# A change to a kernel

A Trainium2 kernel in Tile for eight cores. Each change is traced through the code before it is run; then its result is given, and at the end why.

## The inputs

From the reference program:

~~~python
kernel_name = 'mk_prb_d1_jaxref_r4_c24616'
~~~

The reference program's inputs, by name, type and shape, before any split over the cores:

~~~text
L0_attn_x: bfloat16 [4, 2048, 512]
L0_attn_mu_r: bfloat16 [512]
L0_attn_mu_k: bfloat16 [512]
L0_attn_mu_v: bfloat16 [512]
L0_attn_wkv_w: bfloat16 [512]
L0_attn_wkv_u: bfloat16 [512]
L0_attn_Wr: bfloat16 [512, 512]
L0_attn_Wk: bfloat16 [512, 512]
L0_attn_Wv: bfloat16 [512, 512]
L0_attn_Wo: bfloat16 [512, 512]
L0_ffn_W1: bfloat16 [2048, 512]
L0_ffn_W2: bfloat16 [512, 2048]
L0_ffn_W3: bfloat16 [2048, 512]
~~~

## The kernel

This version passes the check below.

~~~python
import numpy as np
import concourse.bass as bass
from concourse import mybir
from concourse.replica_groups import get_cc_xor_peer_info
F32 = mybir.dt.float32
BF = mybir.dt.bfloat16
AF = mybir.ActivationFunctionType
ALU = mybir.AluOpType
AX = mybir.AxisListType
ET = mybir.EngineType
T = 1024
HT = 512
GROUPS = [list(range(8))]
def input_shard_spec():
    return {
        "L0_attn_x": (("core_a", "core_b"), None, None),
        "L0_ffn_W2": (("core_a", "core_b", "hbm"), None),
    }
def _hadamard(n):
    h = np.array([[1.0]])
    while h.shape[0] < n:
        h = np.block([[h, h], [h, -h]])
    return h
def kernel(tc, ins, outs):
    import ml_dtypes
    nc = tc.nc
    V, S, G, PE = nc.vector, nc.scalar, nc.gpsimd, nc.tensor
    out = outs[0][:, :, :].flatten_outer_dims()
    x = ins["L0_attn_x"][:, :, :].flatten_outer_dims()
    bf = ml_dtypes.bfloat16
    ident_d = nc.inline_tensor(np.eye(128).astype(bf), name="ident_c")
    had_d = nc.inline_tensor(_hadamard(128).astype(bf), name="had_c")
    mask_d = nc.inline_tensor(np.array([[i % 2] * 128 for i in range(8)], np.float32), name="mask_c")
    fix = tc.sbuf_pool(name="fix", bufs=1)
    psum = tc.psum_pool(name="ps", bufs=1)
    with fix as fp, psum as pp, tc.manual_schedule(engines={ET.Activation, ET.DVE, ET.PE, ET.Pool, ET.SP}):
        def bank(name, shape=None, dt=F32):
            return pp.tile(shape or [128, 512], dt, name=name, tag="ps", bufs=6)
        def obank(name):
            return pp.tile([128, 512], F32, name=name, tag="o", bufs=2)
        w1t = fp.tile([128, 4, 2048], BF, name="w1t")
        w3t = fp.tile([128, 4, 2048], BF, name="w3t")
        w2all = fp.tile([128, 8, 1024], BF, name="w2all")
        wot = fp.tile([128, 4, 512], BF, name="wot")
        xa = fp.tile([128, 4, HT], BF, name="xa")
        xa1 = fp.tile([128, 4, 4, 128], BF, name="xa1")
        kf = fp.tile([128, 4, T], F32, name="kf")
        vb = fp.tile([128, 4, T], BF, name="vb")
        rs = fp.tile([128, 4, T], BF, name="rs")
        ident = fp.tile([128, 128], BF, name="ident")
        st = fp.tile([128, 12], F32, name="st")
        stall = fp.tile([128, 9, 12], F32, name="stall")
        init = fp.tile([128, 12], F32, name="init")
        wv_ = fp.tile([128, 4], BF, name="wv_")
        uv_ = fp.tile([128, 4], BF, name="uv_")
        weff = fp.tile([128, 4], F32, name="weff")
        uh = fp.tile([128, 4], F32, name="uh")
        nweff = fp.tile([128, 4], F32, name="nweff")
        mixr = [fp.tile([128, 2 * (T + 2)], BF, name=f"mixr{h}") for h in range(2)]
        wrt = fp.tile([128, 4, 512], BF, name="wrt")
        hid = {}
        pend = []
        bg = []
        def flush():
            while pend:
                pend.pop(0)()
        credit = [0.0]
        def fill(budget):
            credit[0] += budget
            while bg and credit[0] >= bg[0][0] / 2:
                c, f = bg.pop(0)
                f()
                credit[0] -= c
            if not bg:
                credit[0] = 0.0
        def mm(b, w, hf, i, c0=0, c1=4):
            for c in range(c0, c1):
                PE.matmul(b[:], w[:, c, i * 128 : (i + 1) * 128], xa[:, c, :], start=c == 0, stop=c == 3)
        def silu(g):
            sg = fp.tile([128, HT], BF, name="sg", tag="sg", bufs=3)
            S.activation(out=sg[:], in_=g[:], func=AF.Silu)
            return sg
        def mul(hf, i, sg, u, pool):
            h = (pool or fp).tile([128, HT], BF, name="hid", tag=f"hid{hf}", bufs=16)
            V.tensor_tensor(out=h[:], in0=sg[:], in1=u[:], op=ALU.mult)
            hid[hf, i] = h
        def up(hf, i, pool=None, banks=bank):
            g, u = banks("g"), banks("u")
            mm(g, w1t, hf, i)
            mm(u, w3t, hf, i)
            sg = silu(g)
            flush()
            pend.append(lambda: mul(hf, i, sg, u, pool))
        V.memset(stall[:, 0, 0:4], -1e38)
        V.memset(stall[:, 0, 4:8], 1.0)
        V.memset(stall[:, 0, 8:12], 0.0)
        p1 = tc.sbuf_pool(name="p1", bufs=1)
        with p1 as p:
            xt = p.tile([128, 8, 512], BF, name="xt")
            xt0 = p.tile([128, 2, 512], BF, name="xt0")
            nc.sync.dma_start(out=xt0[:], in_=x.rearrange("(h n p) f -> n p h f", p=128, h=2)[0])
            nc.sync.dma_start(out=ident[:], in_=ident_d[:, :])
            wtile = p.tile([128, 512], BF, name="wtile")
            G.memset(wtile[:], 1.0 / 512.0)
            xprev = p.tile([128, 4], BF, name="xprev")
            mask = p.tile([128, 1], F32, name="mask")
            had = p.tile([128, 128], BF, name="had")
            iota = p.tile([128, T], F32, name="iota")
            wkt = p.tile([128, 4, 512], BF, name="wkt")
            wvt = p.tile([128, 4, 512], BF, name="wvt")
            w2s = p.tile([128, 16, 64], BF, name="w2s")
            w2raw = p.tile([128, 16, 64], BF, name="w2raw")
            mus = p.tile([128, 3, 4], BF, name="mus")
            muf = p.tile([128, 3, 4], F32, name="muf")
            pid = nc.partition_id()
            half = pid % 2
            S.preload_act_table_set("natural_log_exp_and_others")
            base = half * T
            def load_x(c, eng):
                eng.dma_start(
                    out=xt[:, 2 * c : 2 * c + 2, :],
                    in_=x[bass.ds(base + c * 256, 256), :].rearrange("(n p) f -> p n f", p=128),
                )
            S.dma_start(out=xt[:, 1, :], in_=x[bass.ds(base + 128, 128), :])
            load_x(1, S)
            S.dma_start(out=wv_[:], in_=ins["L0_attn_wkv_w"][:].rearrange("(k p) -> p k", p=128))
            G.dma_start(out=xprev[:], in_=x[bass.ds(half * (T - 1), 1), :].rearrange("o (c p) -> p (o c)", p=128))
            G.dma_start(out=mask[:], in_=mask_d[bass.ds(pid, 1), :].rearrange("o p -> p o"))
            for m, nm in enumerate(("L0_attn_mu_k", "L0_attn_mu_v", "L0_attn_mu_r")):
                G.dma_start(out=mus[:, m, :], in_=ins[nm][:].rearrange("(k p) -> p k", p=128))
            def load_ffn(c, a=0, b=512):
                sl = slice(c * 512 + a, c * 512 + b)
                nc.sync.dma_start_transpose(out=w1t[:, :, sl], in_=ins["L0_ffn_W1"][sl, :])
                nc.sync.dma_start_transpose(out=w3t[:, :, sl], in_=ins["L0_ffn_W3"][sl, :])
            load_ffn(0, 0, 256)
            load_x(2, nc.sync)
            load_ffn(0, 256, 512)
            load_x(3, nc.sync)
            nc.sync.dma_start_transpose(out=wkt[:], in_=ins["L0_attn_Wk"][:, :])
            nc.sync.dma_start_transpose(out=w2raw[:], in_=ins["L0_ffn_W2"][:, :])
            nc.sync.dma_start_transpose(out=wvt[:], in_=ins["L0_attn_Wv"][:, :])
            G.dma_start(out=had[:], in_=had_d[:, :])
            G.dma_start(out=uv_[:], in_=ins["L0_attn_wkv_u"][:].rearrange("(k p) -> p k", p=128))
            load_ffn(1)
            stt = p.tile([128, 8, 6], F32, name="stt")
            mv = p.tile([128, 8, 2], F32, name="mv")
            rstd = p.tile([128, 8], F32, name="rstd")
            xb = p.tile([128, 4, T + 2], BF, name="xb")
            mhalf = p.tile([128, 2], F32, name="mhalf")
            G.memset(mhalf[:], -0.5)
            gen_iota = lambda: G.iota(iota[:], pattern=[[-1, T]], base=T - 1, channel_multiplier=0, allow_small_or_imprecise_dtypes=True)
            pts = {}
            epst = p.tile([128, 1], F32, name="epst")
            V.memset(epst[:], 1e-5)
            def rsqrt_act(o_, v_, eps):
                S.activation(out=o_, in_=v_, func=AF.Ln, bias=eps)
                S.activation(out=o_, in_=o_, func=AF.Exp, scale=-0.5)
            def ln_stat(g):
                s2 = slice(2 * g, 2 * g + 2)
                for n in range(2 * g, 2 * g + 2):
                    V.bn_stats(out=stt[:, n, :], in_=xt[:, n, :])
                for n in range(2 * g, 2 * g + 2):
                    V.bn_aggr(out=mv[:, n, :], in_=stt[:, n, :])
                if g < 2:
                    rsqrt_act(rstd[:, s2], mv[:, s2, 1], epst[:])
                else:
                    G.tensor_scalar(out=rstd[:, s2], in0=mv[:, s2, 1], scalar1=1e-5, scalar2=None, op0=ALU.add)
                    G.tensor_tensor(out=rstd[:, s2], in0=rstd[:, s2], in1=mhalf[:], op=ALU.pow)
            def ln_norm(g):
                for n in range(2 * g, 2 * g + 2):
                    V.tensor_scalar(out=xt[:, n, :], in0=xt[:, n, :], scalar1=mv[:, n, 0:1], scalar2=rstd[:, n : n + 1], op0=ALU.subtract, op1=ALU.mult)
            def x1(a, b):
                return xa1[:, a // 128 : b // 128, :, :].rearrange("p n c t -> p c n t")
            def t4(v):
                return v.rearrange("p c (n t) -> p c n t", t=128)
            def ln_tp(g):
                n0 = 2 * (g - 2)
                nc.sync.dma_start_transpose(
                    out=xa1[:, n0 : n0 + 2, :, :].rearrange("p n c t -> p (n c) t"),
                    in_=xt[:, 2 * g : 2 * g + 2, :].rearrange("p n f -> p (n f)"),
                )
            def shift(g):
                o_ = g * 256 + 1
                V.tensor_copy(out=t4(xb[:, :, o_ : o_ + 256]), in_=x1((g - 2) * 256, (g - 1) * 256))
            xd = p.tile([128, 4], F32, name="xd")
            xd2 = p.tile([128, 4], BF, name="xd2")
            mp_ = p.tile([128, 2], F32, name="mp_")
            rp_ = p.tile([128, 1], F32, name="rp_")
            zt = [p.tile([128, T], F32, name=f"z{j}") for j in range(4)]
            wb = bank("warm")
            def warm(k):
                for _ in range(k):
                    PE.matmul(wb[:], wtile[:, 0:128], wtile[:], start=True, stop=True)
            def xin(n):
                return xt0[:, bass.ds(half, 1), :].rearrange("p o f -> p (o f)") if n == 0 else xt[:, n, :]
            def t_stat(n):
                V.bn_stats(out=stt[:, n, :], in_=xin(n))
                V.bn_aggr(out=mv[:, n, :], in_=stt[:, n, :])
            def t_rs(n):
                rsqrt_act(rstd[:, n : n + 1], mv[:, n, 1:2], epst[:])
            def t_norm(n):
                V.tensor_scalar(out=xt[:, n, :], in0=xin(n), scalar1=mv[:, n, 0:1], scalar2=rstd[:, n : n + 1], op0=ALU.subtract, op1=ALU.mult)
            def t_tp(n):
                pt = (obank if n < 2 else bank)("pt")[:, 0:256].bitcast(BF).rearrange("p (c t) -> p c t", c=4)
                for c in range(4):
                    PE.transpose(pt[:, c, :], xt[:, n, c * 128 : (c + 1) * 128], ident[:])
                pts[n] = pt
            def t_evac(n):
                S.copy(out=xa[:, :, n * 128 : (n + 1) * 128], in_=pts[n][:])
            def t_shift(n):
                V.tensor_copy(out=xb[:, :, n * 128 + 1 : n * 128 + 129], in_=pts[n][:])
            def mmt(b, w, i, t0, t1):
                for c in range(4):
                    PE.matmul(b[:, t0:t1], w[:, c, i * 128 : (i + 1) * 128], xa[:, c, t0:t1], start=c == 0, stop=c == 3)
            pv = bank("pv")
            def prev_mean():
                for c in range(4):
                    PE.matmul(pv[:, 0:1], wtile[:, 0:128], xprev[:, c : c + 1], start=c == 0, stop=c == 3)
                V.tensor_scalar(out=xd[:], in0=xprev[:], scalar1=pv[:, 0:1], scalar2=None, op0=ALU.subtract)
                G.tensor_tensor(out=xd2[:], in0=xd[:], in1=xd[:], op=ALU.mult)
            def prev_var():
                for c in range(4):
                    PE.matmul(pv[:, 8:9], wtile[:, 0:128], xd2[:, c : c + 1], start=c == 0, stop=c == 3)
                V.tensor_scalar(out=mp_[:, 1:2], in0=pv[:, 8:9], scalar1=1e-5, scalar2=None, op0=ALU.add)
                G.tensor_tensor(out=rp_[:], in0=mp_[:, 1:2], in1=mhalf[:, 0:1], op=ALU.pow)
                G.tensor_tensor(out=rp_[:], in0=rp_[:], in1=mask[:], op=ALU.mult)
            warm(10)
            t_stat(0)
            t_rs(0)
            t_stat(1)
            t_rs(1)
            t_norm(0)
            t_tp(0)
            t_evac(0)
            t_norm(1)
            prev_mean()
            gen_iota()
            t_stat(2)
            warm(2)
            t_tp(1)
            t_evac(1)
            t_rs(2)
            t_stat(3)
            gs = [bank("g") for _ in range(2)]
            us = [bank("u") for _ in range(2)]
            t_norm(2)
            mmt(gs[0], w1t, 0, 0, 128)
            mmt(gs[1], w1t, 1, 0, 128)
            mmt(gs[0], w1t, 0, 128, 256)
            mmt(gs[1], w1t, 1, 128, 256)
            prev_var()
            mmt(us[0], w3t, 0, 0, 128)
            t_tp(2)
            t_rs(3)
            t_evac(2)
            t_norm(3)
            S.activation(out=nweff[:], in_=wv_[:], func=AF.Exp)
            G.tensor_scalar(out=weff[:], in0=nweff[:], scalar1=-1.0, scalar2=None, op0=ALU.mult)
            G.tensor_copy(out=muf[:], in_=mus[:])
            mmt(us[1], w3t, 1, 0, 128)
            mmt(us[0], w3t, 0, 128, 256)
            t_tp(3)
            t_evac(3)
            S.preload_act_table_set("silu_and_others")
            mmt(us[1], w3t, 1, 128, 256)
            for n in range(4):
                t_shift(n)
            V.tensor_scalar(out=xb[:, :, 0:1], in0=xd[:].rearrange("p (c o) -> p c o", o=1), scalar1=rp_[:, 0:1], scalar2=None, op0=ALU.mult)
            mmt(gs[0], w1t, 0, 256, 384)
            mmt(gs[1], w1t, 1, 256, 384)
            mmt(us[0], w3t, 0, 256, 384)
            mmt(gs[0], w1t, 0, 384, 512)
            mmt(gs[1], w1t, 1, 384, 512)
            G.tensor_scalar(out=zt[2][:], in0=iota[:], scalar1=weff[:, 2:3], scalar2=None, op0=ALU.mult)
            dd = [p.tile([128, 4, HT], BF, name=f"dd{h}") for h in range(2)]
            def diff(hf, a=0, b=HT):
                sl = slice(hf * HT + a, hf * HT + b)
                o_, i_ = dd[hf][:, :, a:b], xb[:, :, sl]
                V.tensor_tensor(out=t4(o_), in0=x1(a, b) if hf else t4(xa[:, :, a:b]), in1=t4(i_), op=ALU.subtract)
            def mix_mul(m, hf, eng, dst=None):
                t = dst if dst is not None else p.tile([128, 4, HT], BF, name="mixt", tag="mixt", bufs=3)
                for c in range(4):
                    if eng is S:
                        S.activation(out=t[:, c, :], in_=dd[hf][:, c, :], func=AF.Copy, scale=muf[:, m, c : c + 1])
                    else:
                        eng.tensor_scalar(out=t[:, c, :], in0=dd[hf][:, c, :], scalar1=muf[:, m, c : c + 1], scalar2=None, op0=ALU.mult)
                return t
            def mix_add(t, hf, eng):
                eng.tensor_tensor(out=t[:], in0=t[:], in1=xb[:, :, hf * HT : (hf + 1) * HT], op=ALU.add)
            def add_c(t, hf, cs):
                for c in cs:
                    G.tensor_tensor(out=t[:, c, :], in0=t[:, c, :], in1=xb[:, c, hf * HT : (hf + 1) * HT], op=ALU.add)
            def proj(t, w, dst, hf):
                for j in range(4):
                    b = bank("pb")
                    for c in range(4):
                        PE.matmul(b[:], w[:, c, j * 128 : (j + 1) * 128], t[:, c, :], start=c == 0, stop=c == 3)
                    S.copy(out=dst[:, j, hf * HT : (hf + 1) * HT], in_=b[:])
            nmx = p.tile([128, 4], F32, name="nmx")
            nm2 = p.tile([128, 8], F32, name="nm2")
            et = [xt[:, 2 * j : 2 * j + 2, :].rearrange("p n f -> p (n f)") for j in range(4)]
            def zadd(j, hf):
                sl = slice(hf * HT, (hf + 1) * HT)
                if j < 2:
                    V.scalar_tensor_tensor(out=zt[j][:, sl], in0=iota[:, sl], scalar=weff[:, j : j + 1], in1=kf[:, j, sl], op0=ALU.mult, op1=ALU.add)
                else:
                    G.tensor_tensor(out=zt[j][:, sl], in0=zt[j][:, sl], in1=kf[:, j, sl], op=ALU.add)
            def zred(j, hf):
                sl = slice(hf * HT, (hf + 1) * HT)
                V.tensor_reduce(out=nm2[:, 2 * j + hf : 2 * j + hf + 1], in_=zt[j][:, sl], axis=AX.X, op=ALU.max, negate=True)
            mr = [m_[:, 0:2048].rearrange("p (c t) -> p c t", c=4) for m_ in mixr]
            mmt(us[0], w3t, 0, 384, 512)
            mmt(us[1], w3t, 1, 256, 512)
            diff(0)
            mk0 = mix_mul(0, 0, V)
            mix_add(mk0, 0, V)
            for i in range(2):
                sg = silu(gs[i])
                pend.append(lambda i=i, sg=sg: mul(0, i, sg, us[i], None))
            g2, u2 = bank("g"), bank("u")
            mm(g2, w1t, 0, 2)
            mm(u2, w3t, 0, 2)
            sg2 = silu(g2)
            g3, u3 = obank("g"), obank("u")
            mm(g3, w1t, 0, 3)
            mm(u3, w3t, 0, 3)
            mv0 = mix_mul(1, 0, S)
            sg3 = silu(g3)
            flush()
            mul(0, 2, sg2, u2, None)
            add_c(mv0, 0, (0, 1))
            ln_stat(2)
            add_c(mv0, 0, (2,))
            ln_stat(3)
            add_c(mv0, 0, (3,))
            mul(0, 3, sg3, u3, None)
            ln_norm(2)
            ln_norm(3)
            G.tensor_scalar(out=zt[3][:], in0=iota[:], scalar1=weff[:, 3:4], scalar2=None, op0=ALU.mult)
            proj(mk0, wkt, kf, 0)
            ln_tp(2)
            ln_tp(3)
            for c in range(2, 4):
                load_ffn(c)
            nc.sync.dma_start_transpose(out=wrt[:], in_=ins["L0_attn_Wr"][:, :])
            nc.sync.dma_start_transpose(out=wot[:], in_=ins["L0_attn_Wo"][:, :])
            up(0, 4)
            flush()
            shift(2)
            diff(1, 0, 256)
            shift(3)
            diff(1, 256, 512)
            ta = p.tile([128, 16, 64], F32, name="ta")
            tb = p.tile([128, 16, 64], F32, name="tb")
            for q in range(2):
                b = bank("wb")
                PE.matmul(b[:], had[:], w2raw[:, 8 * q : 8 * q + 8, :].rearrange("p a d -> p (a d)"), start=True, stop=True)
                S.activation(out=ta[:, 8 * q : 8 * q + 8, :].rearrange("p a d -> p (a d)"), in_=b[:], func=AF.Copy, scale=float(1.0 / np.sqrt(2048.0)))
            bfly = []
            src, dst = ta, tb
            for lv, h in enumerate((1, 2, 4, 8)):
                d_ = w2s if lv == 3 else dst
                sv = src[:].rearrange("p (g z h) d -> p g z (h d)", z=2, h=h)
                dv = d_[:].rearrange("p (g z h) d -> p g z (h d)", z=2, h=h)
                for o_, op in ((0, ALU.add), (1, ALU.subtract)):
                    bfly.append((dv[:, :, o_, :], sv[:, :, 0, :], sv[:, :, 1, :], op))
                src, dst = d_, src
            def butterfly(k):
                for _ in range(k):
                    o_, a_, b_, op = bfly.pop(0)
                    G.tensor_tensor(out=o_, in0=a_, in1=b_, op=op)
            for j in (2, 3):
                zadd(j, 0)
            butterfly(4)
            mk1 = p.tile([128, 4, HT], BF, name="mixt", tag="mixt", bufs=3)
            for c in range(4):
                V.tensor_scalar(out=mk1[:, c, :], in0=dd[1][:, c, :], scalar1=muf[:, 0, c : c + 1], scalar2=None, op0=ALU.mult)
                V.tensor_tensor(out=mk1[:, c, :], in0=mk1[:, c, :], in1=xb[:, c, HT : 2 * HT], op=ALU.add)
            proj(mv0, wvt, vb, 0)
            up(0, 5)
            mv1 = mix_mul(1, 1, S)
            zadd(0, 0)
            zred(0, 0)
            for c in range(4):
                V.tensor_tensor(out=mv1[:, c, :], in0=mv1[:, c, :], in1=xb[:, c, HT : 2 * HT], op=ALU.add)
            proj(mk1, wkt, kf, 1)
            zadd(1, 0)
            zred(1, 0)
            S.preload_act_table_set("exp_and_others")
            proj(mv1, wvt, vb, 1)
            for j in (2, 3):
                zadd(j, 1)
            butterfly(4)
            for j in range(4):
                if j < 2:
                    zadd(j, 1)
                else:
                    zred(j, 0)
                zred(j, 1)
                V.tensor_tensor(out=nmx[:, j : j + 1], in0=nm2[:, 2 * j : 2 * j + 1], in1=nm2[:, 2 * j + 1 : 2 * j + 2], op=ALU.min)
                S.activation(out=et[j], in_=zt[j][:], func=AF.Exp, bias=nmx[:, j : j + 1], accum_out=st[:, 4 + j : 5 + j])
            V.tensor_scalar(out=st[:, 0:4], in0=nmx[:], scalar1=-1.0, scalar2=None, op0=ALU.mult)
            for j in range(4):
                V.scalar_tensor_tensor(out=et[j], in0=et[j], scalar=1.0, in1=vb[:, j, :], op0=ALU.mult, op1=ALU.mult, accum_out=st[:, 8 + j : 9 + j])
            S.preload_act_table_set("silu_and_others")
            up(0, 6)
            up(0, 7)
            flush()
            mix_mul(2, 0, V, mr[0])
            up(0, 8, banks=obank)
            mix_mul(2, 1, S, mr[1])
            flush()
            V.tensor_scalar(out=uh[:], in0=uv_[:], scalar1=0.5, scalar2=None, op0=ALU.mult)
            mix_add(mr[1], 1, V)
            with tc.collective(replica_groups=GROUPS, shared_outs=[stall[:]], sems=1) as cc:
                inc = cc.remote_dma_broadcast_einops(stall[:, 1:9, :], st[:], remote_sem=cc.sems[0], repeat="R p f -> S p R f")
                cc.wait_inc(cc.sems[0], inc, acquire=[stall[:]])
            with tc.collective(replica_groups=GROUPS, shared_outs=[w2all[:]], sems=1) as cc:
                inc = cc.remote_dma_broadcast_einops(w2all[:], w2s[:].rearrange("p a d -> p (a d)"), remote_sem=cc.sems[0], repeat="R p f -> S p R f")
                cc.wait_inc(cc.sems[0], inc, acquire=[w2all[:]])
            mix_add(mr[0], 0, G)
        slot = half * pid
        p2 = tc.sbuf_pool(name="p2", bufs=1, reuse_waits="tile")
        with p2 as p:
            w2v = w2all[:].rearrange("p r (a d) -> p r a d", d=64)
            PT = [p.tile([128, T + 1], F32, name=f"P{j}") for j in range(4)]
            AT = [p.tile([128, T], F32, name=f"A{j}") for j in range(4)]
            EB = [p.tile([128, T], BF, name=f"E{j}") for j in range(4)]
            AA = [mixr[j // 2][:, (j % 2) * (T + 2) : (j % 2) * (T + 2) + T + 1] for j in range(4)]
            xr = p.tile([128, 8, 512], BF, name="xr")
            o1 = [p.tile([128, 512], F32, name=f"o1_{n}") for n in range(4)]
            def upq(q, i):
                b = bank("gu")
                bv = b[:].rearrange("p (n t) -> p n t", t=128)
                for k, w in enumerate((w1t, w3t)):
                    for c in range(4):
                        PE.matmul(bv[:, 2 * k : 2 * k + 2, :], w[:, c, i * 128 : (i + 1) * 128], xa1[:, 2 * q : 2 * q + 2, c, :], start=c == 0, stop=c == 3)
                sg = fp.tile([128, HT], BF, name="sg", tag="sg", bufs=3)
                S.activation(out=sg[:, 0:256], in_=b[:, 0:256], func=AF.Silu)
                flush()
                def mulq():
                    h = p.tile([128, 256], BF, name="hidq", tag="hidq", bufs=32)
                    V.tensor_tensor(out=h[:], in0=sg[:, 0:256], in1=b[:, 256:512], op=ALU.mult)
                    hid[q + 1, i] = h
                pend.append(mulq)
            def ffn_mm(o, n, stop, c0=0, c1=512):
                hf, q = (0, n) if n < 4 else ((n - 2) // 2, n % 2)
                for i in range(16):
                    PE.matmul(o[:, c0:c1], hid[hf, i][:, q * 128 : (q + 1) * 128], w2v[:, c0 // 64 : c1 // 64, i, :], start=i == 0, stop=stop and i == 15)
            def wo_mm(o, n, start, c0=0, c1=512):
                for j in range(4):
                    PE.matmul(o[:, c0:c1], rs[:, j, n * 128 : (n + 1) * 128], wot[:, j, c0:c1], start=start and j == 0, stop=j == 3)
            pieces = [(n, 0, 512) for n in range(6)] + [(6, 0, 256), (6, 256, 512), (7, 0, 256), (7, 256, 384), (7, 384, 512)]
            gath = [nc.dram_tensor(f"gath{k}", [7, 128, 512], BF)[:, :, :] for k in range(6)]
            tail = [kf[:, j, :].bitcast(BF)[:, 0:1792].rearrange("p (r f) -> r p f", r=7) for j in range(4)]
            gath += tail[0:3] + [tail[3][:, :, 0:128], tail[3][:, :, 128:256]]
            obs = {}
            def down0(n):
                o = bank("o")
                ffn_mm(o, n, True)
                pend.append(lambda: V.tensor_tensor(out=o1[n][:], in0=o[:], in1=xr[:, n, :], op=ALU.add))
            def finish(k):
                n, c0, c1 = pieces[k]
                o = (bank if n < 2 else obank)("o")
                if n < 4:
                    wo_mm(o, n, True)
                    res = o1[n][:]
                else:
                    res = xr[:, n, c0:c1]
                    ffn_mm(o, n, False, c0, c1)
                    wo_mm(o, n, False, c0, c1)
                ob = p.tile([128, 512], BF, name="ob", tag="ob", bufs=6)
                V.tensor_tensor(out=ob[:, c0:c1], in0=o[:, c0:c1], in1=res, op=ALU.add)
                (nc.sync if n < 4 else S).dma_start(out=out[n * 128 : (n + 1) * 128, c0:c1], in_=ob[:, c0:c1])
                obs[k] = ob[:, c0:c1]
            def send(ks):
                for arm in tc.SwitchCoreId([ET.Pool], n=128):
                    rank = arm.logical % 8
                    if rank == 0:
                        if ks[0] in (0, 6):
                            cc.wait_entry_barrier(synchronizes=gath[:6] if ks[0] == 0 else tail)
                        tot = 0
                        for r in range(1, 8):
                            tot += bin(get_cc_xor_peer_info(arm.logical + r, r, node_id_4=arm.node_id_4).peer_dma_mask).count("1")
                        for k in ks:
                            cc.wait_inc(cc.sems[k % 6], tot, acquire=[gath[k]])
                    else:
                        peer = get_cc_xor_peer_info(arm.logical, rank, node_id_4=arm.node_id_4)
                        for k in ks:
                            cc.remote_dma(
                                gath[k][rank - 1],
                                obs[k],
                                remote_sem=cc.sems[k % 6],
                                pid=peer.peer_pid,
                                routing_id=peer.peer_routing_id,
                                dma_engine_mask=peer.peer_dma_mask,
                            )
            def fetch(k, k1=None):
                n, c0, c1 = pieces[k]
                pat = "(r n p) f -> n r p f" if k < 6 else "(r n p) f -> n p r f"
                dst = out.rearrange(pat, r=8, p=128)[n]
                src = gath[k]
                if k1 is not None:
                    c1 = pieces[k1][2]
                    src = tail[3]
                if k < 6:
                    dst = dst[1:8, :, c0:c1]
                else:
                    dst = dst[:, 1:8, c0:c1]
                    src = src.rearrange("r p f -> p r f")
                nc.sync.dma_start(out=dst, in_=src, cond=(pid == 0))
            def a_ini():
                V.tensor_copy(out=init[:], in_=stall[:, bass.ds(slot, 1), :].rearrange("p o f -> p (o f)"))
            def a_step(j):
                P = PT[j]
                V.tensor_copy(out=P[:, 0:1], in_=init[:, j : j + 1])
                V.tensor_tensor_scan(out=P[:, 1:], data0=weff[:, j : j + 1].to_broadcast([128, T]), data1=kf[:, j, :], initial=init[:, j : j + 1], op0=ALU.add, op1=ALU.max)
                G.tensor_tensor(out=kf[:, j, :], in0=kf[:, j, :], in1=P[:, 0:T], op=ALU.subtract)
            def a_min(j):
                V.tensor_scalar(out=AT[j][:], in0=kf[:, j, :], scalar1=nweff[:, j : j + 1], scalar2=0.0, op0=ALU.add, op1=ALU.max)
                V.tensor_scalar(out=PT[j][:, 0:T], in0=kf[:, j, :], scalar1=nweff[:, j : j + 1], scalar2=0.0, op0=ALU.add, op1=ALU.min)
            def a_exp(j):
                S.activation(out=AT[j][:], in_=AT[j][:], func=AF.Exp, scale=-1.0)
                S.activation(out=EB[j][:], in_=PT[j][:, 0:T], func=AF.Exp)
            def burst_a(js, hf):
                flush()
                S.preload_act_table_set("exp_and_others")
                bs = []
                for j in range(4):
                    b = obank("pr") if j >= 2 else bank("pr")
                    for c in range(4):
                        PE.matmul(b[:], wrt[:, c, j * 128 : (j + 1) * 128], mr[hf][:, c, :], start=c == 0, stop=c == 3)
                    bs.append(b)
                for n, j in enumerate(js):
                    a_exp(j)
                    for q in (2 * n, 2 * n + 1):
                        S.activation(out=rs[:, q, hf * HT : (hf + 1) * HT], in_=bs[q][:], func=AF.Tanh, scale=0.5)
                S.preload_act_table_set("silu_and_others")
            def b_bb(j):
                G.tensor_tensor(out=AA[j][:, 1:], in0=EB[j][:], in1=vb[:, j, :], op=ALU.mult)
                V.tensor_copy(out=PT[j][:, 0:1], in_=init[:, 4 + j : 5 + j])
                V.tensor_tensor_scan(out=PT[j][:, 1:], data0=AT[j][:], data1=EB[j][:], initial=init[:, 4 + j : 5 + j], op0=ALU.mult, op1=ALU.add)
            def b_aa(j):
                V.tensor_copy(out=AA[j][:, 0:1], in_=init[:, 8 + j : 9 + j])
                V.tensor_tensor_scan(out=AA[j][:, 1:], data0=AT[j][:], data1=AA[j][:, 1:], initial=init[:, 8 + j : 9 + j], op0=ALU.mult, op1=ALU.add)
            def b_r(j):
                G.tensor_tensor(out=AA[j][:, 0:T], in0=AA[j][:, 0:T], in1=EB[j][:], op=ALU.mult)
            def r_aff(j):
                V.tensor_scalar(out=rs[:, j, :], in0=rs[:, j, :], scalar1=0.5, scalar2=0.5, op0=ALU.mult, op1=ALU.add)
            def burst_b():
                S.preload_act_table_set("natural_log_exp_and_others")
                for j in range(4):
                    S.activation(out=PT[j][:, 0:T], in_=PT[j][:, 0:T], func=AF.Ln)
                    S.activation(out=EB[j][:], in_=PT[j][:, 0:T], func=AF.Exp, scale=-1.0)
                    G.tensor_tensor(out=kf[:, j, :], in0=kf[:, j, :], in1=PT[j][:, 0:T], op=ALU.subtract)
                S.preload_act_table_set("silu_and_others")
            al = {}
            def c_act(j, hf):
                sl = slice(hf * HT, (hf + 1) * HT)
                S.activation(out=kf[:, j, sl], in_=kf[:, j, sl], func=AF.Tanh, bias=uh[:, j : j + 1], scale=0.5)
                al[j, hf] = p.tile([128, HT], BF, name="al", tag="al", bufs=3)
                S.activation(out=al[j, hf][:], in_=kf[:, j, sl], func=AF.Copy, scale=0.5, bias=0.5)
            def c_step(j, hf):
                sl = slice(hf * HT, (hf + 1) * HT)
                R = AA[j][:, sl]
                q = p.tile([128, HT], BF, name="q", tag="q", bufs=2)
                V.tensor_tensor(out=q[:], in0=vb[:, j, sl], in1=R, op=ALU.subtract)
                V.tensor_tensor(out=q[:], in0=q[:], in1=al[j, hf][:], op=ALU.mult)
                V.tensor_tensor(out=q[:], in0=q[:], in1=R, op=ALU.add)
                V.tensor_tensor(out=rs[:, j, sl], in0=rs[:, j, sl], in1=q[:], op=ALU.mult)
            def ups(hf, i0, i1, budget=1.3):
                for i in range(i0, i1):
                    up(hf, i, p if hf else None)
                    fill(budget)
            todo = [(q, i) for q in range(2) for i in range(16)]
            def upqs(k, budget):
                for _ in range(k):
                    upq(*todo.pop(0))
                    fill(budget)
            ups(0, 9, 11, 0)
            a_ini()
            a_step(0)
            credit[0] = -0.8
            for f_, j in ((a_step, 1), (a_min, 0), (a_step, 2), (a_min, 1)):
                bg.append((2.3 if f_ is a_step else 1.3, lambda f_=f_, j=j: f_(j)))
            ups(0, 11, 14, 1.5)
            fill(99)
            burst_a((0, 1), 0)
            S.dma_start(out=xr[:], in_=x[bass.ds(half * T, T), :].rearrange("(n p) f -> p n f", p=128))
            a_step(3)
            a_min(2)
            ups(0, 14, 16, 0)
            b_bb(0)
            flush()
            a_min(3)
            burst_a((2, 3), 1)
            b_bb(1)
            upqs(2, 0)
            flush()
            for n in range(4):
                r_aff(n)
            b_bb(2)
            upqs(2, 0)
            down0(0)
            down0(1)
            b_bb(3)
            flush()
            burst_b()
            down0(2)
            b_aa(0)
            b_aa(1)
            down0(3)
            pend.pop(0)()
            b_aa(2)
            b_aa(3)
            for n in range(4):
                b_r(n)
            for j in range(4):
                c_act(j, 0)
                bg.append((1.9, lambda j=j: c_step(j, 0)))
                upqs(3, 0.75)
            fill(99)
            upqs(2, 0)
            flush()
            with tc.collective(replica_groups=GROUPS, shared_outs=gath[:6], sems=6) as cc:
                for n in range(4):
                    finish(n)
                    send([n])
                for n in range(4):
                    fetch(n)
                for j in range(4):
                    c_act(j, 1)
                    bg.append((1.9, lambda j=j: c_step(j, 1)))
                    upqs(2, 0.75)
                fill(99)
                flush()
                for n in (4, 5):
                    finish(n)
                    send([n])
                    fetch(n)
            with tc.collective(replica_groups=GROUPS, shared_outs=tail, sems=5, stream="tail") as cc:
                upqs(6, 0)
                flush()
                for k in range(6, 9):
                    finish(k)
                    send([k])
                    fetch(k)
                finish(9)
                finish(10)
                send([9, 10])
                fetch(9, 10)
~~~

## The check

Each version is built for the chip and then run in the instruction-level simulator with its race detector on. The run must end, and the outputs must be finite and agree with the reference within bounds. A version can fail by a data race, a semaphore race, a deadlock, NaN or inf, wrong values, a read of memory that it has not written, or a refusal by the build. The simulator fills memory that was never written with NaN and refuses most reads of bytes that still belong to an earlier tile. Tile gives a tile its slot at its first write; tiles of one tag take their slots in the order in which the code first writes them, while other ready work may be reordered; a deadlock over slots is found when the kernel is built.

## Change 1, to the kernel above

~~~diff
--- before.py
+++ after.py
@@ -458,7 +458,7 @@
             def down0(n):
                 o = bank("o")
                 ffn_mm(o, n, True)
-                pend.append(lambda: V.tensor_tensor(out=o1[n][:], in0=o[:], in1=xr[:, n, :], op=ALU.add))
+                return lambda: S.copy(out=o1[n][:], in_=o[:])
             def finish(k):
                 n, c0, c1 = pieces[k]
                 o = (bank if n < 2 else obank)("o")
@@ -547,9 +547,11 @@
                 G.tensor_tensor(out=AA[j][:, 0:T], in0=AA[j][:, 0:T], in1=EB[j][:], op=ALU.mult)
             def r_aff(j):
                 V.tensor_scalar(out=rs[:, j, :], in0=rs[:, j, :], scalar1=0.5, scalar2=0.5, op0=ALU.mult, op1=ALU.add)
-            def burst_b():
+            def burst_b(evac):
                 S.preload_act_table_set("natural_log_exp_and_others")
                 for j in range(4):
+                    if j in evac:
+                        evac[j]()
                     S.activation(out=PT[j][:, 0:T], in_=PT[j][:, 0:T], func=AF.Ln)
                     S.activation(out=EB[j][:], in_=PT[j][:, 0:T], func=AF.Exp, scale=-1.0)
                     G.tensor_tensor(out=kf[:, j, :], in0=kf[:, j, :], in1=PT[j][:, 0:T], op=ALU.subtract)
@@ -601,22 +603,25 @@
                 r_aff(n)
             b_bb(2)
             upqs(2, 0)
-            down0(0)
-            down0(1)
+            e0 = down0(0)
+            e1 = down0(1)
             b_bb(3)
             flush()
-            burst_b()
-            down0(2)
+            burst_b({1: e0, 3: e1})
+            down0(2)()
             b_aa(0)
             b_aa(1)
-            down0(3)
-            pend.pop(0)()
+            e3 = down0(3)
             b_aa(2)
             b_aa(3)
             for n in range(4):
                 b_r(n)
+            for n in range(4):
+                G.tensor_tensor(out=o1[n][:], in0=o1[n][:], in1=xr[:, n, :], op=ALU.add)
             for j in range(4):
                 c_act(j, 0)
+                if j == 0:
+                    e3()
                 bg.append((1.9, lambda j=j: c_step(j, 0)))
                 upqs(3, 0.75)
             fill(99)
~~~

### Trace

1. The diff, hunk by hunk.
 - `down0`: the V add of PSUM bank `o` and `xr[:, n, :]` into `o1[n]`, formerly queued on `pend`, becomes a returned closure `S.copy(out=o1[n][:], in_=o[:])`. It touches tag `ps` (6 bufs) and `o1[0..3]`.
 - `burst_b(evac)`: takes a dict and calls `evac[j]()` at the head of trip j, on S.
 - Call site: `e0`, `e1` are kept and passed as `{1: e0, 3: e1}`; `down0(2)()` runs its copy at once; `e3 = down0(3)` is kept; `pend.pop(0)()` is removed.
 - New loop: `G.tensor_tensor(out=o1[n][:], in0=o1[n][:], in1=xr[:, n, :], op=ALU.add)` for n = 0..3, after the `b_r` loop.
 - In the `c_act(j, 0)` loop: `e3()` runs when j == 0.

2. The new copy: is it legal? S reads PSUM fp32 `[128, 512]` (one bank) and writes SBUF fp32 `o1[n]`. ScalarE may read PSUM. Shapes match. Which activation table is active? In `burst_b` it is `natural_log_exp_and_others`; for `down0(2)()` and `e3` it is the silu set. The Trainium skill's ScalarE page says that cheap functions, copy among them, appear in every shipped set. This closes.

3. The new G add: legal? `o1` is fp32 in SBUF, `xr` is bf16 in SBUF, and no operand is in PSUM, which GpSimd cannot reach. Shapes are `[128, 512]` on each side, and input and output coincide exactly. Legal.

4. The `pend` list after the removals. Before `e0 = down0(0)`, `upqs(2, 0)` has left one `mulq` in `pend`. The `flush()` after `b_bb(3)` runs it. `down0` no longer appends, so `pend` is empty from there until the next `upq`. The removed `pend.pop(0)()` would have failed on an empty list; it is gone, so this agrees. In the old code the pop ran `down0(2)`'s add and the add of `down0(3)` was run by the `flush()` in the next `upq`. Both now have replacements: `down0(2)()` and `e3()`.

5. Can the later evacuation deadlock over `ps` slots? `e0` and `e1` hold two of six banks from `down0(0)` until trips 1 and 3 of `burst_b`. Between them the code writes no further bank: `b_bb(3)` uses G and V only, and `flush()` frees a `gu` bank. `down0(2)` then takes a third or reused slot, and its copy follows at once on S. `down0(3)` takes another, freed by `e3()` after `c_act(0, 0)`.
 The next bank request is `upqs(3, 0.75)`, which comes after `e3()` in code order. S before `e3` waits, among other things, for: PE's `ffn_mm` into the banks that its copies read, `burst_b`'s Ln on `PT[j]` (V, `b_bb`), and `c_act(0, 0)` on `kf[:, 0, :]`, which G wrote in `burst_b`. None of these needs a bank from a later instruction. PE's `ffn_mm` for n = 0..3 needs `hid[0, 0..15]`, flushed before, and `w2v`. No cycle appears.

6. Do `e0` and `e1` disturb `burst_b`? They write only `o1[0]` and `o1[1]`, which nothing else in that block names. PE writes and S reads of one bank are ordered by the tracked dependency on the tile. This closes.

7. Who writes each `o1[n]` before the G add reads it? The order in which the code issues:
 - trip 1 of `burst_b`: S copies `o` into `o1[0]`;
 - trip 3: S copies into `o1[1]`;
 - `down0(2)()`: S copies into `o1[2]`;
 - `e3 = down0(3)`: PE writes the bank; the closure is stored and not called;
 - `b_aa(2)`, `b_aa(3)`, four `b_r`;
 - G adds for n = 0, 1, 2, 3;
 - `c_act(0, 0)`, then `e3()`: S copies into `o1[3]`.
 For n = 0, 1 and 2 the copy comes before the add, so a read-after-write dependency holds the add until S is done. These three close.

8. For n = 3: is there an earlier writer of `o1[3]`? The tile is made by `o1 = [p.tile([128, 512], F32, name=f"o1_{n}") for n in range(4)]`, which writes nothing. A search of the printed code for writes to `o1` gives only the closure in `down0` and the new G loop. Nothing else carries that name, and no memset reaches it. The G add with n = 3 therefore has `in0=o1[3][:]` as the first access of that tile, in the very instruction that first writes it.

9. Could scheduling put `e3()` ahead of that add? Dependencies are drawn from the traced order: G reads and writes `o1[3]`, then S writes it. That is a write after a read and a write after a write, so the copy is made to wait for the add. The order is fixed the wrong way round and does not vary with timing. The `tc.manual_schedule` line names Activation and Pool too, which offers no way to exchange them either. Because the pair is ordered, it is not a data race.

10. What does the add find? Pool `p2` opens after `p1` closes with `reuse_waits="tile"`, so the bytes of `o1[3]` are either untouched memory, which the simulator fills with NaN, or bytes last held by a `p1` tile. In both cases the read is of data that `o1[3]` never received.

11. What would follow if the read were let through? `e3()` then overwrites `o1[3]` with the bare FFN sum. `finish(3)` takes `res = o1[n][:]` and adds only the `wo_mm` result, so rows 384..511 would lack the residual `xr[:, 3, :]`. That would be finite wrong values, met only at the output, much later than the read.

12. Is `xr` ready for the adds? `S.dma_start(out=xr[:], ...)` is issued after the first `burst_a`, before the adds, and covers all eight n. It is a tracked write, so this side is sound.

13. Weighing. Slots, tables, operand legality and `pend` all close. The G add for n = 3 reads `o1[3]` before any write, on every schedule. The missing residual in rows 384..511 is a second, later consequence of the same misplacement. The forecast is a failure by a read of unwritten memory, at the fourth G add, ahead of any comparison of values.

Verdict before the run: it reads memory that it has not written, or goes out of bounds (chance of passing: 3 in 100).

### Result

The version read memory that it had not written, or went out of bounds.

~~~text
concourse.bass_interp.WorkerFailure: Worker process crashed during simulation: 1 (exit code 1), 2 (exit code 1), 3 (exit code 1), 4 (exit code 1), 6 (exit code 1), 7 (exit code 1), 8 (exit code 1)
Worker 1 raised RuntimeError: Attempt to read data for sbuf tensor o1_3_692 (id: 98) accessed memory that's potentially conflicting with
- dd0_328 (line 275, id: 54)
- dd1_329 (line 275, id: 55)
(The other workers' errors are in this exception's `raised`, and on stderr.)
~~~

## Trying a fix

Steps 7 and 8 found this fault. Worker 1's `o1_3_692` (id 98) is `o1[3]`, read by the fourth G add before `e3()` writes it. Its bytes still belong to `dd0_328` (id 54) and `dd1_329` (id 55), step 10's second case. The fourth add must follow `e3()`.

~~~diff
--- before.py
+++ after.py
@@ -617,5 +617,5 @@
             for n in range(4):
                 b_r(n)
-            for n in range(4):
+            for n in range(3):
                 G.tensor_tensor(out=o1[n][:], in0=o1[n][:], in1=xr[:, n, :], op=ALU.add)
             for j in range(4):
@@ -623,4 +623,5 @@
                 if j == 0:
                     e3()
+                    G.tensor_tensor(out=o1[3][:], in0=o1[3][:], in1=xr[:, 3, :], op=ALU.add)
                 bg.append((1.9, lambda j=j: c_step(j, 0)))
                 upqs(3, 0.75)
~~~

The first access of `o1[3]` becomes the S copy, a write that waits for the old `dd0` and `dd1` uses, and the add then restores the residual before `finish(3)`. No tile or bank is added. G now waits for S at `e3()`, but S there needs only PE's `down0(3)` and other earlier work, so no cycle forms. The remaining risk is a fault the early stop hid, such as a race later in `p2`; it looks small. Chance of passing: 91 in 100.

The patched version was refused by the build.

~~~text
[INTERNAL_ERROR] [NCC_INLA001] Unhandled exception with message: === BIR verification failed ===
Reason: Output access pattern illegal partition step.
Instruction: I-2272
Opcode: RemoteDMABroadcastHostgenTriggerAnt
Instruction Source: (RemoteDMABroadcastHostgenTriggerAnt: I-2272)Source Kernel "test_kernel:timed_kernel"File "kernel.py",line 647
~~~

### A second try, on top of the first

The run shows the unwritten read of `o1[3]` no longer reported; the build now refuses something else. By the printed numbering (`dd0` at 275), line 647 is `with tc.collective(... shared_outs=tail ...)`, so I-2272 is likely the ready broadcast made there. `tail` is built with `"p (r f) -> r p f"`: its first dimension is r, stepping 256 bf16 elements, while partitions come second. The Trainium skill's SBUF page says that the partitions come from dim 0, which must step one row. That fits "Output access pattern illegal partition step"; `stall` and `w2all` put partitions first. The same lines stand in the passing kernel, so why the refusal shows only here is not visible in the message. One repair is to make `tail` partition-first and index r second in `send` and `fetch`, with the same bytes.

~~~diff
--- before.py
+++ after.py
@@ -453,5 +453,5 @@
             pieces = [(n, 0, 512) for n in range(6)] + [(6, 0, 256), (6, 256, 512), (7, 0, 256), (7, 256, 384), (7, 384, 512)]
             gath = [nc.dram_tensor(f"gath{k}", [7, 128, 512], BF)[:, :, :] for k in range(6)]
-            tail = [kf[:, j, :].bitcast(BF)[:, 0:1792].rearrange("p (r f) -> r p f", r=7) for j in range(4)]
+            tail = [kf[:, j, :].bitcast(BF)[:, 0:1792].rearrange("p (r f) -> p r f", r=7) for j in range(4)]
             gath += tail[0:3] + [tail[3][:, :, 0:128], tail[3][:, :, 128:256]]
             obs = {}
@@ -489,5 +489,5 @@
                         for k in ks:
                             cc.remote_dma(
-                                gath[k][rank - 1],
+                                gath[k][rank - 1] if k < 6 else gath[k][:, rank - 1, :],
                                 obs[k],
                                 remote_sem=cc.sems[k % 6],
@@ -508,5 +508,4 @@
                 else:
                     dst = dst[:, 1:8, c0:c1]
-                    src = src.rearrange("r p f -> p r f")
                 nc.sync.dma_start(out=dst, in_=src, cond=(pid == 0))
             def a_ini():
~~~

With `tail` partition-first, every `tail` pattern begins with 128 partitions stepping one row, and the r and f steps stay inside it. `tail[3][:, :, 0:128]` then keeps its meaning, and the send targets and fetch sources name the same bytes as before, so values and counts stay. The risk is the diagnosis: the passing kernel had the old form too, so the refused pattern may come from elsewhere in the collective's entry, and the simulator has not yet judged the later part. Chance of passing: 62 in 100.

The patched version passed the check.

The run confirms that both messages are gone; the patched version was not run on a chip. Moving the fourth add behind `e3()` cures the read, keeps the copies on S, and gives up the place of that add ahead of `c_act(0, 0)`. The `tail` hunks are meant to write the same bytes with partitions first. That line 647's ready broadcast carried the pattern is a guess at left-out library code, and no run tested those hunks alone.

## Why change 1 failed

The deciding rule comes from the check's text: most reads of bytes that still belong to an earlier tile are refused, and a tile has its data only once something has written it. Before the change a single V instruction read `o` and `xr` and wrote `o1[n]`, so `o1[n]` was never an input before it was filled. The change made it an input as well, and for n = 3 placed the add ahead of its copy.

The second message rests on another rule, which the SBUF page gives for the compute engines: their on-chip operand takes its partitions from dim 0, which must step one row. The second patch is meant to keep it for `tail`. The kernel before the change passed with the old pattern, so the runs do not show what brought the refusal out after the first patch.

A chip would be harmed by the first fault too: by the code, `e3()` follows the add and overwrites `o1[3]` with `o` alone, so `finish(3)` would output token rows 384 to 511 without `xr[:, 3, :]` (not run).

The trace in hindsight. The forecast was right. Step 8 decided it, by listing all writers of `o1`. Step 10 left two possibilities, untouched memory or bytes of a `p1` tile, and the message settles the second. Step 11's consequence, the lost residual, is not run; the patched version lacks it, because its fourth add follows `e3()`. The two of six `ps` banks that step 5 counts for `e0` and `e1` agree with `bufs=6`, and the patched version keeps those copies where they were. The trace did not look at `tail`, which the change does not touch; the refusal appeared only once the first read was mended.

To carry over. When an evacuation becomes a stored closure and its consumer a separate instruction, find where each closure is called, not where it is made, and check that every call precedes the first read of the tile it fills.
